# A change to a kernel

A Trainium2 kernel in raw Bass. Each change is traced through the code before it is run; then its result is given, and at the end why.

## The inputs

From the reference program:

~~~python
kernel_name = 'mk_decoder_postln_d1_seqx_r8_eb2bc0'
~~~

The reference program's inputs, by name, type and shape:

~~~text
x: float32 [2, 256, 512]
ctx_4096: float32 [2, 512, 512]
L0_attn_w_attn: float32 [512, 1536]
L0_attn_b_attn: float32 [1536]
L0_attn_w_proj: float32 [512, 512]
L0_attn_b_proj: float32 [512]
L0_xattn_Wq: float32 [512, 4096]
L0_xattn_Wk: float32 [512, 1024]
L0_xattn_Wv: float32 [512, 1024]
L0_xattn_Wo: float32 [4096, 512]
L0_xattn_q_norm_w: float32 [128]
L0_xattn_k_norm_w: float32 [128]
L0_ffn_up: float32 [16, 32, 128]
L0_ffn_down: float32 [16, 128, 32]
L0_ffn_perm: int32 [512]
~~~

## The kernel

This version passes the check below. Parts that the changes do not touch are left out, as marked.

~~~python
from contextlib import ExitStack
import concourse.bass as bass
from concourse import mybir
P = 128
ALU = mybir.AluOpType
ACT = mybir.ActivationFunctionType
AX = mybir.AxisListType
F32 = mybir.dt.float32
F32R = mybir.dt.float32r
I32 = mybir.dt.int32
B, S, D = 2, 256, 512
TOK = B * S
TT = TOK // P
KT = D // P
C = 512
CT = C // P
# ... lines 17 to 21 left out
XH, KVH, HD = 32, 8, 128
GRP = XH // KVH
KEYS = C + S
KTL = KEYS // P
HALF = KEYS // 2
X_SCALE = float(HD) ** -0.5
RMS_EPS = 1e-6
FH, FD, FM = 16, 32, 128
HPT = P // FD
def three_passes(nc, out, a_hi, a_lo, b_hi, b_lo, first, last):
    nc.tensor.matmul(out, a_hi, b_hi, start=first, stop=False)
    nc.tensor.matmul(out, a_hi, b_lo, start=False, stop=False)
    return nc.tensor.matmul(out, a_lo, b_hi, start=False, stop=last)
def f32(ap):
    return ap.bitcast(F32)
class Tensors:
    def __init__(self, nc, ctx):
        self.nc, self.ctx = nc, ctx
    def sb(self, name, shape, dt=F32):
        return self.ctx.enter_context(self.nc.sbuf_tensor(name, shape, dt))
    def sem(self, name):
        return self.ctx.enter_context(self.nc.semaphore(name))
HB = SA_HEADS * B
PER_TILE = P // SA_DIM
LT = S // P
# ... lines 47 to 52 stand in the diff
    order = [("S", 0), ("W", 5), ("V", 0), ("E", (0, 0)), ("V", 1), ("E", (0, 1)), ("V", 2), ("E", (0, 2)), ("CT", 0), ("CX", 0), ("V", 3),
             ("E", (0, 3)), ("R", (0, 0)), ("W", 6), ("R", (0, 1))]
    q = 0
    def parts(count):
        nonlocal q
        for _ in range(count):
            n, r = divmod(q, PARTS)
            if r in (1, 3) and n >= 1:
                order.append(("KT", (n - 1, r // 2)))
            if r == 5 and n + 1 < B * CT:
                order.append(("CT", n + 1))
            order.append(("part", (n, r)))
            if r in (1, 3) and n >= 1:
                order.append(("KX", (n - 1, r // 2)))
            if r == 5 and n + 1 < B * CT:
                order.append(("CX", n + 1))
            q += 1
# ... lines 70 to 105 left out
    order += [("Y", 2), ("Y", 3), ("LN", 2)]
    parts(1)
    order += [("X1", 2), ("LN", 3)]
    parts(1)
# ... lines 110 to 119 stand in the diff
    with ExitStack() as ctx:
        t = Tensors(nc, ctx)
        xT_hi, xT_lo = k.x1_hi, k.x1_lo
# ... lines 123 to 131 stand in the diff
        cols = t.sb("cols", [P, NCOLS])
        nw = t.sb("nw", [P, 1])
        even = t.sb("even", [P, 1])
        odd = t.sb("odd", [P, 1])
# ... lines 136 to 144 stand in the diff
        rinv = t.sb("rinv_self", [P, 2, QUAD, 2])
        stats = t.sb("stats1", [P, TT, 6])
# ... lines 147 to 154 stand in the diff
        k_ms = t.sb("k_ms", [P, KVH])
# ... lines 156 to 163 stand in the diff
        w_in = [t.sem(f"w_in{i}") for i in range(KT)]
# ... lines 165 to 168 left out
        qk_ps, q_out, k_out = t.sem("qk_ps"), t.sem("q_out"), t.sem("k_out")
# ... lines 170 to 173 left out
        p_made, rinv_made, norm_made = t.sem("p_made_self"), t.sem("rinv_made_self"), t.sem("norm_made_self")
# ... lines 175 to 181 left out
        ct_ps, ct_hi, ct_lo = t.sem("ct_ps"), t.sem("ct_hi"), t.sem("ct_lo")
# ... lines 183 to 189 stand in the diff
        block = ctx.enter_context(nc.Block())
        ORDER = order_of_work()
        GH = KVH // 2
        RING, GROUPS = (4, 7), (5, 6)
# ... lines 194 to 201 stand in the diff
                continue
            place[what, a] = at, before[at]
            before[at] = what, a
        def bank_of(what, a):
            if what == "part":
                a = (a[0], a[1] - a[1] % 2)
# ... lines 208 to 213 stand in the diff
        def split_of(p, i):
            if p < 7:
                return w_hi[:, SLOT[p], i, :], w_lo[:, SLOT[p], i, :]
            return k.wq_hi[:, i, :], k.wq_lo[:, i, :]
        @block.sync
        def _(sp):
# ... lines 220 to 247 left out
            for n in range(ROWS):
# ... lines 249 to 254 left out
                if n == B * CT + LT:
                    sp.wait_ge(k_store, 16 * n)
# ... lines 257 to 263 stand in the diff
        @block.gpsimd
        def _(pool):
            nc.gpsimd.memset(ident[:], 0.0).then_inc(const, 1)
            nc.gpsimd.iota(rel, [[1, S]], base=-P, channel_multiplier=-1,
# ... lines 268 to 303 left out
            for what, a in ORDER:
# ... lines 305 to 312 left out
                elif what == "part":
                    n, r = a
                    if r in (3, 5) and n < ROWS:
                        g = r // 2 - 1
# ... lines 317 to 322 stand in the diff
                        .then_inc(rstd_made, 1)
        @block.scalar
        def _(act):
            def weights_hi(p, i):
                act.wait_ge(w_in[i], 16 * (p + 1))
                nc.scalar.activation(split_of(p, i)[0], w_raw[:, i, :], ACT.Copy).then_inc(w_his, 1)
# ... lines 329 to 332 left out
            def exponentials(c, i):
                act.wait_ge(s_half, QUAD * c + i + 1)
                act.wait_ge(s_out, QUAD * c + i + 1)
                for qt, (a, e) in enumerate(((0, P), (P, 3 * P))):
                    nc.scalar.activation(s_sb[:, c % 2, i, a:e], s_sb[:, c % 2, i, a:e], ACT.Exp,
                                         bias=nm[:, c % 2, i, qt:qt + 1], scale=-1.0,
                                         accum_out=rsum[:, c % 2, i, qt:qt + 1]).then_inc(p_made, 1)
            def attention_hi(n):
                b, m, _ = QUADS[2 * n]
                act.wait_ge(o_ps, n + 1)
                nc.scalar.activation(xT_hi[:, m, b * S:(b + 1) * S], bank[:, bank_of("PV", n), 0:S], ACT.Identity,
                                     bias=cols[:, 2 * KT + m:2 * KT + m + 1]).then_inc(at_hi, 1)
            def keys_transposed(n, g):
                act.wait_ge(kt_ps, 2 * n + g + 1)
                if n >= 1:
                    act.wait_ge(k_store, 16 * n)
# ... lines 349 to 354 stand in the diff
                    act.wait_ge(g_ps, 4 * n + g + 1)
                    if n >= 1:
                        act.wait_ge(kt_ps, 2 * n + g - 1)
                    nc.scalar.activation(k_rows[:, w, :].rearrange("p h e -> p (h e)"),
                                         bank[:, bank_of("part", (n, 2 * g)), :], ACT.Copy).then_inc(kg_out, 1)
# ... lines 360 to 388 left out
            for what, a in ORDER:
# ... lines 390 to 413 left out
                elif what == "part":
                    part(*a)
                elif what == "XT":
                    act.wait_ge(x1t_ps, a + 1)
# ... lines 418 to 426 stand in the diff
            nc.vector.memset(minus_half[:], -0.5).then_inc(mask, 1)
# ... lines 428 to 431 left out
            nc.vector.tensor_scalar(odd[:], even[:], -1.0, -SA_SCALE, ALU.mult, ALU.add).then_inc(mask, 1)
# ... lines 433 to 438 left out
                nc.vector.tensor_tensor(cT_lo[:, n % 2, :, :], bank[:, bank_of("CT", n), :].rearrange("p (k t) -> p k t", k=KT),
                                        f32(cT_hi[:, n % 2, :, :]), ALU.subtract).then_inc(ct_lo, 1)
# ... lines 441 to 453 left out
            def take_transposed(c, i):
                if c == 0 and i == 0:
                    dve.wait_ge(xb_made, TT)
                dve.wait_ge(pt_ps, QUAD * c + i + 1)
                nc.vector.tensor_copy(pT[:, c % 2, i, :], bank[:, bank_of("T", (c, i)), 0:3 * P]).then_inc(pt_out, 1)
            def attention_lo(n):
                b, m, _ = QUADS[2 * n]
                w = slice(b * S, (b + 1) * S)
                dve.wait_ge(at_hi, n + 1)
# ... lines 463 to 477 stand in the diff
                    g = r // 2 - 1
                    dve.wait_ge(ksq_made, 2 * n + g + 1)
                    nc.vector.tensor_reduce(k_ss[:, GH * g:GH * (g + 1)], k_sq[:], AX.X, ALU.add).then_inc(kss_made, 1)
                    w = slice(GH * g, GH * (g + 1))
# ... lines 482 to 494 stand in the diff
                                        f32(xT_hi[:, :, tokens(j)]), ALU.subtract).then_inc(xt_lo, 1)
# ... lines 496 to 511 left out
            for what, a in ORDER:
# ... lines 513 to 527 left out
                elif what == "LN":
# ... lines 529 to 536 left out
                    nc.vector.tensor_scalar(var[:, a:a + 1], mv[:, a, 1:2], LN_EPS, None, ALU.add).then_inc(var_made, 1)
                elif what == "XT":
                    dve.wait_ge(x1t_hi, a + 1)
                    nc.vector.tensor_tensor(xT_lo[:, :, tokens(a)],
                                            bank[:, bank_of("XT", a), :].rearrange("p (k t) -> p k t", k=KT),
                                            f32(xT_hi[:, :, tokens(a)]), ALU.subtract).then_inc(x1t_lo, 1)
                elif what == "X1":
# ... lines 544 to 550 stand in the diff
                        nc.vector.tensor_tensor_reduce(out=k.q_sq[:, a, w], in0=bank[:, a, w], in1=k.q[:, a, w],
                                                       scale=1.0, scalar=0.0, op0=ALU.mult, op1=ALU.add,
                                                       accum_out=k.q_ss[:, a * GRP + g:a * GRP + g + 1])\
                            .then_inc(ss_part, 1)
        @block.tensor
        def _(pe):
            def drained(what, a):
                held, i = place[what, a][1]
                if held == "V":
                    pe.wait_ge(v_out, 2 * (i + 1))
                elif held == "T":
                    pe.wait_ge(pt_out, QUAD * i[0] + i[1] + 1)
                elif held == "PV":
                    pe.wait_ge(at_lo, i + 1)
                elif held == "CT":
                    pe.wait_ge(ct_lo, i + 1)
                elif held == "KT":
# ... lines 568 to 579 stand in the diff
                for i in range(KT):
                    last = nc.tensor.transpose(bank[:, j, tokens(i)], x[:, j, i * P:(i + 1) * P], ident[:])
# ... lines 582 to 606 left out
            def scores(c):
                b, m, odds = QUADS[c]
                keys = kT_odd if odds else kT_even
                if c >= 1:
                    pe.wait_ge(s_out, QUAD * c)
                if c < NQ // 2:
                    pe.wait_ge(k_out, m + 1)
                    pe.wait_ge(k_odd_out, m + 1)
                for qt in range(LT):
                    for i in range(QUAD):
                        r = slice(32 * i, 32 * (i + 1))
                        last = nc.tensor.matmul(bank[:, i, qt * P:(2 * qt + 1) * P],
                                                qT[r, m, b * S + qt * P:b * S + (qt + 1) * P],
                                                keys[r, m, b * S:b * S + (qt + 1) * P], start=True, stop=True)
                        if qt == LT - 1:
                            last.then_inc(s_ps, 1)
# ... lines 623 to 626 left out
                    last = nc.tensor.transpose(bank[:, bank_of("T", (c, i)), tokens(j)], s_sb[:, c % 2, i, tokens(j)], ident[:])
# ... lines 628 to 645 left out
                    last = nc.tensor.transpose(bank[:, bank_of("CT", n), tokens(i)], c_raw[:, tokens(i)], ident[:])
# ... lines 647 to 651 left out
                    last = nc.tensor.transpose(bank[:, bank_of("KT", (n, g)), tokens(h)], k_rows[:, GH * g + h, :], ident[:])
# ... lines 653 to 677 left out
            for what, a in ORDER:
# ... lines 679 to 700 left out
                elif what == "XT":
                    pe.wait_ge(x1_made, a + 1)
                    drained("XT", a)
                    for i in range(KT):
                        last = nc.tensor.transpose(bank[:, bank_of("XT", a), tokens(i)], x[:, a, i * P:(i + 1) * P], ident[:])
                    last.then_inc(x1t_ps, 1)
                elif what == "Q":
                    pe.wait_ge(x1t_lo, a + 1)
# ... lines 709 to 720 stand in the diff
FILLERS = ((("W", 2), ("QT", 2), ("QT", 3), ("W", 3)),
           (("Q", 0), None, None, ("Q", 1)),
           (("Q", 2), ("QT", 0), ("QT", 1), ("W", 0)),
# ... lines 724 to 728 left out
class Turn:
    BEFORE = 2
    EACH = UNITS * KTL + 2 * TT + TT
    def __init__(self, i, first=False, more=True, ahead=True):
        self.i, self.first, self.more, self.ahead = i, first, more, ahead
        begin, shift = (self.BEFORE, 0) if first else (self.BEFORE - 2 + self.EACH * i, self.BEFORE - 2)
        shift = self.BEFORE if first else shift
        self.use, self.bank = {}, {}
# ... lines 737 to 756 left out
        order = [("T", 0), ("S", 0), ("T", 1), f[0], f[1], ("T", 2), ("O", 0), ("S", 1), ("T", 3), ("O", 1),
                 ("S", 2), ("T", 4), ("O", 2), ("S", 3), ("T", 5), ("O", 3), f[2], f[3], ("O", 4), ("O", 5)]
# ... lines 759 to 763 left out
        order = [("T", 0), ("T", 1), ("E", 0), f[0], f[1], ("T", 2), ("T", 3), ("E", 1), ("T", 4), ("E", 2),
                 ("T", 5), ("E", 3), f[2], f[3], ("O", 0)]
        return [e for e in order if e is not None and (e[0] != "E" or self.scored(s))]
    def vector_order(self, s):
        f = self.fillers(s)
        order = [("T", 0), ("M", 0), ("T", 1), ("I", 0), f[0], f[1], ("T", 2), ("M", 1), ("T", 3), ("M", 2), ("I", 1),
# ... lines 770 to 772 left out
        return [e for e in order if e is not None and (e[0] not in "MI" or self.scored(s))]
assert Turn.EACH % RING == 0
def cross_attention(nc, d, k):
# ... lines 776 to 820 stand in the diff
                                                       t.sem("x2_made"))
# ... lines 822 to 833 left out
        def first_bank(use):
            return 4 + use % RING
# ... lines 836 to 842 left out
        def columns(b):
            return slice(2 * b * GRP, 2 * (b + 1) * GRP)
        @block.sync
        def _(sp):
            wq_view = d["Wq"].rearrange("(k p) (h n) -> h p k n", p=P, n=D)
            wo_view = d["Wo"].rearrange("(h g p) n -> h p g n", p=HD, g=GRP)
            def load_keys(b, i):
                sp.dma_start(k_raw[b][:], k.kT_dram[i, :, b * KEYS:(b + 1) * KEYS]).then_inc(k_in[b], 16)
            def load_values(b, i):
                sp.dma_start(v_raw[:, b, :], k.v_dram[i, :, b * KEYS:(b + 1) * KEYS]).then_inc(v_in[b], 16)
            def load_wq(i):
                sp.dma_start(wq_raw[:], wq_view[i, :, :, :]).then_inc(wq_in, 16)
# ... lines 855 to 861 stand in the diff
            load_wq(1)
            load_wo(0)
            sp.wait_ge(k_split, 2)
            load_keys(0, 1)
            sp.wait_ge(v_split, 2)
            load_values(0, 1)
            sp.wait_ge(k_split, 4)
            load_keys(1, 1)
            sp.wait_ge(wq_split, PIECE)
# ... lines 871 to 896 left out
        def _(pool):
# ... lines 898 to 922 left out
            def inverse_rms(b, i):
                pool.wait_ge(ms_made, 2 * i + b - 1)
                nc.gpsimd.tensor_tensor(q_inv[:, columns(b)], q_ms[:, columns(b)], minus_half[:, columns(b)], ALU.pow)\
                    .then_inc(inv_made, 1)
            def norm(n, s):
# ... lines 928 to 940 stand in the diff
            nc.gpsimd.tensor_tensor(q_inv[:, columns(1)], q_ms[:, columns(1)], minus_half[:, columns(1)], ALU.pow)\
                .then_inc(first_inv, 1)
            pool.wait_ge(first_q_ps, 2)
# ... lines 944 to 1006 left out
        def _(act):
# ... lines 1008 to 1010 left out
            def split_queries(tt, use, at):
                act.wait_ge(ring_full, use + 1)
                nc.scalar.activation(qT_hi[:, :, tt * P:(tt + 1) * P], bank[:, at, :].rearrange("p (g t) -> p g t", g=GRP),
                                     ACT.Copy).then_inc(qt_his, 1)
            def exponentials(n, u, j, at):
                s = UT * (u % 2) + j
                act.wait_ge(nm_made, n + 1)
# ... lines 1018 to 1031 stand in the diff
            def body(turn):
                i = turn.i
# ... lines 1034 to 1052 left out
        def _(dve):
# ... lines 1054 to 1072 left out
            def split_queries(tt, i, at):
                dve.wait_ge(qt_his, TT * i + tt + 1)
                w = slice(tt * P, (tt + 1) * P)
                nc.vector.tensor_tensor(qT_lo[:, :, w], bank[:, at, :].rearrange("p (g t) -> p g t", g=GRP),
                                        f32(qT_hi[:, :, w]), ALU.subtract).then_inc(ring_out, 1)
            def shift(n, u, j, at):
                s = UT * (u % 2) + j
                dve.wait_ge(s_full, n + 1)
                nc.vector.reduce_max(mx[:, s:s + 1], bank[:, at:at + 2, 0:HALF], AX.XY)\
                    .then_inc(mx_made, 1)
                dve.wait_ge(mx_made, n + 1)
                nc.vector.tensor_scalar(nm[:, s:s + 1], mx[:, s:s + 1], q_rms[:, column(u, j)], -1.0,
                                        ALU.mult, ALU.mult).then_inc(nm_made, 1)
            def invert_sum(n, u, j):
                s = UT * (u % 2) + j
                dve.wait_ge(exp_made, n + 1)
                nc.vector.reciprocal(rinv[:, s:s + 1], rsum[:, s:s + 1]).then_inc(rinv_made, 1)
# ... lines 1090 to 1104 stand in the diff
                nc.vector.bn_aggr(k.mv[:, 0, i, :], k.stats[:, i, :]).then_inc(x_mv, 1)
                dve.wait_ge(x_mv, i + 1)
                nc.vector.tensor_scalar(k.var[:, i:i + 1], k.mv[:, 0, i, 1:2], LN_EPS, None, ALU.add).then_inc(var_made, 1)
            def normalise(i):
# ... lines 1109 to 1122 stand in the diff
                    w = slice(g * HD, (g + 1) * HD)
                    nc.vector.tensor_tensor_reduce(out=q_sq[:, 2 + r, w], in0=bank[:, FIRST_Q[r], w], in1=q[:, 2 + r, w],
                                                   scale=1.0, scalar=0.0, op0=ALU.mult, op1=ALU.add,
                                                   accum_out=q_ss[:, (2 + r) * GRP + g:(2 + r) * GRP + g + 1])\
                        .then_inc(first_ss, 1)
            dve.wait_ge(first_ss, 2 * GRP)
# ... lines 1129 to 1176 left out
        def _(pe):
# ... lines 1178 to 1186 left out
            def transposed_queries(tt, i, use, at, first=False):
                if not first:
                    pe.wait_ge(q_out, TT * i + tt + 1 - TT)
                elif tt >= 2:
                    pe.wait_ge(first_q_out, tt - 1)
                if not (first and use < RING):
                    ring_free(use)
# ... lines 1194 to 1204 stand in the diff
                        last = nc.tensor.matmul(bank[:, at + c, 0:HALF], a_hi[:, g, w],
                                                k_part[:, b, c * HALF:(c + 1) * HALF], start=start, stop=stop)
                last.then_inc(s_full, 1)
            def output(tt, i, use, at):
                pe.wait_ge(o_out, UNITS * i + 2 * (tt // 2) + 2)
                w = slice(tt * P, (tt + 1) * P)
                ring_free(use)
                for g in range(GRP):
# ... lines 1213 to 1231 stand in the diff
                    u, b = (s + 1) % UNITS, s // 2
                    for what, a in turn.tensor_order(s):
                        use, at = turn.use.get((s, what, a)), turn.bank.get((s, what, a))
                        if what == "S":
                            if turn.first and s == 0 and a < 2:
                                pe.wait_ge(first_ss, GRP * (a + 1))
# ... lines 1238 to 1282 left out
def feed_forward(nc, d, k):
    with ExitStack() as ctx:
# ... lines 1285 to 1289 left out
        xT_hi = t.sb("x2T_hi", [P, KT, TOK], F32R)
        xT_lo = t.sb("x2T_lo", [P, KT, TOK], F32R)
# ... lines 1292 to 1298 left out
        shift = t.sb("ln_shift", [P, TT])
        yT_hi = t.sb("yT_hi", [P, KT, TOK], F32R)
        yT_lo = t.sb("yT_lo", [P, KT, TOK], F32R)
        x, bank, ident, gather, scatter = k.x, k.bank, k.ident, k.gather, k.scatter
# ... lines 1303 to 1316 left out
        def tokens(j):
            return slice(j * P, (j + 1) * P)
# ... lines 1319 to 1413 left out
        def _(pe):
# ... lines 1415 to 1487 left out
            scatter_group(2, range(TT))
# ... lines 1489 to 1494 stand in the diff
        k = Kept()
        k.x = t.sb("x_rows", [P, TT, D])
        k.x1_hi = t.sb("x1_hi", [P, KT, TOK], F32R)
        k.x1_lo = t.sb("x1_lo", [P, KT, TOK], F32R)
        k.wq_raw = t.sb("wq_raw", [P, KT, D])
        k.wq_hi = t.sb("wq_hi", [P, KT, D], F32R)
        k.wq_lo = t.sb("wq_lo", [P, KT, D], F32R)
        k.q = t.sb("q_rows", [P, TT, D])
        k.q_sq = t.sb("q_sq", [P, TT, D])
        k.k_raw0 = t.sb("xk_raw0", [P, KEYS])
        k.k_in = [t.sem("xk_in0"), t.sem("xk_in1")]
        k.k_store, k.v_store = t.sem("k_store"), t.sem("v_store")
        k.q_ss = t.sb("q_ss", [P, TT * GRP])
        k.q_ms = t.sb("q_ms", [P, TT * GRP])
        k.q_inv = t.sb("q_inv", [P, TT * GRP])
        k.q_rms = t.sb("q_rms", [P, TT * GRP])
        k.minus_half = t.sb("minus_half", [P, TT * GRP])
# ... lines 1512 to 1514 left out
        k.rstd = t.sb("rstd", [P, 2 * TT])
# ... lines 1516 to 1526 stand in the diff
        "Wv": "L0_xattn_Wv", "Wo": "L0_xattn_Wo", "q_norm": "L0_xattn_q_norm_w", "k_norm": "L0_xattn_k_norm_w",
# ... lines 1528 to 1541 left out
~~~

## The check

Each version is built for the chip and then run in the instruction-level simulator with its race detector on. The run must end, and the outputs must be finite and agree with the reference within bounds. A version can fail by a data race, a semaphore race, a deadlock, NaN or inf, wrong values, a read of memory that it has not written, or a refusal by the build. The simulator fills memory that was never written with NaN and refuses most reads of bytes that still belong to an earlier tile.

## Change 1, to the kernel above

~~~diff
--- before.py
+++ after.py
@@ -47,6 +47,7 @@
 ROWS = B * (CT + LT)
 PARTS = 8
 QUAD = 4
+UT = 4
 QUADS = [(b, m, odd) for b in range(B) for m in range(KT) for odd in range(2)]
 NQ = len(QUADS)
 def order_of_work():
@@ -110,10 +111,30 @@
     order += [("XT", 2), ("X1", 3)]
     parts(max(0, (B * CT + 2) * PARTS - q))
     order += [("XT", 3), ("W", 8)]
-    parts(ROWS * PARTS - q)
+    parts(2)
     order.append(("Q", 0))
-    parts(5)
-    order.append(("Q", 1))
+    parts(2)
+    order += [("Q", 1), ("QM", 0)]
+    for i in range(2):
+        parts(1)
+        order.append(("QT", i))
+    parts(2)
+    order.append(("QM", 1))
+    parts(2)
+    order.append(("KS", 0))
+    for j in range(UT):
+        order.append(("XS", j))
+        parts(1)
+        order.append(("XM", j))
+        if j > 0:
+            order.append(("XI", j - 1))
+        order.append(("XE", j))
+    parts(1)
+    order.append(("XI", UT - 1))
+    parts(max(0, ROWS * PARTS - q))
+    parts(4)
+    order.append(("Q", 2))
+    parts(1)
     assert q == ROWS * PARTS + 5
     return order
 def self_attention_and_keys(nc, d, k):
@@ -123,9 +144,9 @@
         w_raw = k.wq_raw
         w_hi = t.sb("w_hi", [P, 4, KT, D], F32R)
         w_lo = t.sb("w_lo", [P, 4, KT, D], F32R)
+        qT, kT_even, kT_odd, bias, s_sb, pT, cT_hi, cT_lo = k.of_first_stage
         SLOT = (0, 1, 2, 3, 0, 1, 2)
         ON_VECTOR, ON_POOL = (0, 1, 2, 4, 6, 8), (3, 5, 7)
-        kT_odd = t.sb("kT_odd", [P, KT, TOK])
         padded = [v[:].rearrange("p t (g e) -> p t g e", e=2 * SA_DIM) for v in (k.q_sq, k.q)]
         NCOLS = 3 * KT + 2
         col_rows = t.sb("col_rows", [NCOLS, P])
@@ -136,9 +157,6 @@
         even_bias = t.sb("even_bias", [P, KT])
         minus_half = k.minus_half
         c_raw, rel = k.k_raw0[:, 0:D], k.k_raw0[:, D:D + S]
-        bias = t.sb("alibi", [P, QUAD, S])
-        s_sb = t.sb("s_self", [P, 2, QUAD, 3 * P])
-        pT = t.sb("pT_self", [P, 2, QUAD, 3 * P])
         proj_bias = pT[:, 0, 0:2, :].rearrange("p i t -> p (i t)")[:, 0:D]
         nm = t.sb("nm_self", [P, 2, QUAD, 2])
         rsum = t.sb("rsum_self", [P, 2, QUAD, 2])
@@ -147,8 +165,6 @@
         mv = t.sb("mv1", [P, TT, 2])
         var = t.sb("var1", [P, TT])
         rstd = t.sb("rstd1", [P, TT])
-        cT_hi = t.sb("cT_hi", [P, 2, KT, P], F32R)
-        cT_lo = t.sb("cT_lo", [P, 2, KT, P], F32R)
         k_rows = t.sb("k_rows", [P, KVH, HD])
         k_sq = t.sb("k_sq", [P, KVH // 2, HD])
         k_ss = t.sb("k_ss", [P, KVH])
@@ -156,8 +172,6 @@
         k_inv = t.sb("k_inv", [P, KVH])
         kT_st = t.sb("kT_st", [P, KVH, P])
         v_st = t.sb("v_st", [P, KVH, HD])
-        qT = t.sb("qT", [P, KT, TOK])
-        kT_even = t.sb("kT_even", [P, KT, TOK])
         x, bank, ident = k.x, k.bank, k.ident
         bias_in, proj_bias_in = t.sem("bias_in"), t.sem("proj_bias_in")
         x_in = [t.sem(f"x_in{j}") for j in range(TT)]
@@ -183,7 +197,7 @@
         g_ps = t.sem("group_ps")
         kg_out, ksq_made, kss_made, kms_made = t.sem("kg_out"), t.sem("ksq_made"), t.sem("kss_made"), t.sem("kms_made")
         kinv_made, knrm_made = t.sem("kinv_made"), t.sem("knrm_made")
-        vg_out = t.sem("vg_out")
+        vg_out, vg_late = t.sem("vg_out"), t.sem("vg_late")
         kt_ps, kt_out = t.sem("kt_ps"), t.sem("kt_out")
         q_ps, q_rows_out, ss_part = t.sem("q_ps_cross"), t.sem("q_rows_out"), t.sem("ss_part1")
         k_store, v_store = k.k_store, k.v_store
@@ -194,8 +208,8 @@
         before = {4: ("V", 0), 7: ("V", 3), 5: ("V", 1), 6: ("V", 2)}
         place = {}
         for what, a in ORDER:
-            if what in ("T", "PV", "CT", "KT", "XT"):
-                at = RING[sum(1 for e in place if e[0] in ("T", "PV", "CT", "KT", "XT")) % 2]
+            if what in ("T", "PV", "CT", "KT", "XT", "QT"):
+                at = RING[sum(1 for e in place if e[0] in ("T", "PV", "CT", "KT", "XT", "QT")) % 2]
             elif what == "Y" or what == "part" and a[1] % 2 == 0 and a[0] < ROWS:
                 at = GROUPS[sum(1 for e in place if e[0] in ("Y", "part")) % 2]
             else:
@@ -208,6 +222,11 @@
             return place[what, a][0]
         def tokens(j):
             return slice(j * P, (j + 1) * P)
+        def half_keys(p):
+            return slice(p * HALF, (p + 1) * HALF)
+        def first_tile(j):
+            g, tt = j // 2, j % 2
+            return g, tt, slice(tt * GRP + g, tt * GRP + g + 1)
         def rows_of(n):
             b, j = (n % B, n // B) if n < B * CT else ((n - B * CT) // LT, CT + (n - B * CT) % LT)
             return b * KTL + j
@@ -257,7 +276,10 @@
                     sp.wait_ge(bias_made, QUAD * NQ)
                     sp.wait_ge(ct_ps, B * CT)
                     sp.dma_start(k.k_raw0[:], k.kT_dram[0, :, 0:KEYS]).then_inc(k.k_in[0], 16)
-                sp.wait_ge(vg_out, 2 * n + 2)
+                    sp.wait_ge(v_store, 16 * n)
+                    sp.dma_start(k.v_raw[:, 0, :], k.v_dram[0, :, 0:KEYS]).then_inc(k.v_in[0], 16)
+                sp.wait_ge(vg_out, n + 1)
+                sp.wait_ge(vg_late, n + 1)
                 sp.dma_start(v_view[:, :, rows_of(n), :], v_st[:]).then_inc(v_store, 16)
                 sp.wait_ge(kt_out, 2 * n + 2)
                 sp.dma_start(k_view[:, :, rows_of(n), :], kT_st[:]).then_inc(k_store, 16)
@@ -317,6 +339,17 @@
                         w = slice(GH * g, GH * (g + 1))
                         pool.wait_ge(kms_made, 2 * n + g + 1)
                         nc.gpsimd.tensor_tensor(k_inv[:, w], k_ms[:, w], minus_half[:, w], ALU.pow).then_inc(kinv_made, 1)
+                        pool.wait_ge(kinv_made, 2 * n + g + 1)
+                        nc.gpsimd.tensor_tensor(k_rows[:, w, :], k_rows[:, w, :], k_inv[:, w].rearrange("p (h a) -> p h a", a=1)
+                                                .to_broadcast([P, GH, HD]), ALU.mult).then_inc(knrm_made, 1)
+                elif what == "QM" and a == 0:
+                    pool.wait_ge(k.first_ms, 1)
+                    nc.gpsimd.tensor_tensor(k.q_inv[:, 0:2 * GRP], k.q_ms[:, 0:2 * GRP], minus_half[:, 0:2 * GRP], ALU.pow)\
+                        .then_inc(k.first_inv, 1)
+                elif what == "XI":
+                    pool.wait_ge(k.rinv_made, a + 1)
+                    nc.gpsimd.tensor_scalar(k.prob[:, a, :], k.prob[:, a, :], k.rinv[:, a:a + 1], 1.0, ALU.mult, ALU.mult)\
+                        .then_inc(k.prob_made, 1)
                 elif what == "LN":
                     pool.wait_ge(var_made, a + 1)
                     nc.gpsimd.tensor_tensor(rstd[:, a:a + 1], var[:, a:a + 1], minus_half[:, 0:1], ALU.pow)\
@@ -349,6 +382,12 @@
                 nc.scalar.activation(kT_st[:, GH * g:GH * (g + 1), :].rearrange("p h e -> p (h e)"),
                                      bank[:, bank_of("KT", (n, g)), :], ACT.Copy, scale=nw[:]).then_inc(kt_out, 1)
             def part(n, r):
+                if r == 0 and n >= 1:
+                    act.wait_ge(g_ps, 4 * n)
+                    if n >= 2:
+                        act.wait_ge(v_store, 16 * (n - 1))
+                    nc.scalar.activation(v_st[:, GH:KVH, :].rearrange("p h e -> p (h e)"),
+                                         bank[:, bank_of("part", (n - 1, 6)), :], ACT.Copy).then_inc(vg_late, 1)
                 if r in (2, 4) and n < ROWS:
                     g = r // 2 - 1
                     w = slice(GH * g, GH * (g + 1))
@@ -418,9 +457,25 @@
                     nc.scalar.activation(xT_hi[:, :, tokens(a)],
                                          bank[:, bank_of("XT", a), :].rearrange("p (k t) -> p k t", k=KT), ACT.Copy)\
                         .then_inc(x1t_hi, 1)
-                elif what == "Q":
+                elif what == "Q" and a < 2:
                     act.wait_ge(q_ps, a + 1)
                     nc.scalar.activation(k.q[:, a, :], bank[:, a, :], ACT.Copy).then_inc(q_rows_out, 1)
+                elif what == "QT":
+                    act.wait_ge(k.ring_full, a + 1)
+                    nc.scalar.activation(k.qT_hi[:, :, tokens(a)],
+                                         bank[:, bank_of("QT", a), :].rearrange("p (g t) -> p g t", g=GRP), ACT.Copy)\
+                        .then_inc(k.qt_his, 1)
+                elif what == "KS":
+                    act.wait_ge(k.k_in[0], 16)
+                    for p in range(2):
+                        nc.scalar.activation(k.k_hi[:, 0, half_keys(p)], k.k_raw0[:, half_keys(p)], ACT.Copy)\
+                            .then_inc(k.first_hi, 1)
+                elif what == "XE":
+                    act.wait_ge(k.nm_made, a + 1)
+                    at = 2 * (a % 2)
+                    nc.scalar.activation(k.prob[:, a, :].rearrange("p (a e) -> p a e", a=2), bank[:, at:at + 2, 0:HALF],
+                                         ACT.Exp, bias=k.nm[:, a:a + 1], scale=k.q_rms[:, first_tile(a)[2]],
+                                         accum_out=k.rsum[:, a:a + 1]).then_inc(k.exp_made, 1)
         @block.vector
         def _(dve):
             nc.vector.memset(even[:], 0.0).then_inc(mask, 1)
@@ -463,15 +518,13 @@
                 nc.vector.scalar_tensor_tensor(out=xT_lo[:, m, w], in0=bank[:, bank_of("PV", n), 0:S],
                                                scalar=cols[:, 2 * KT + m:2 * KT + m + 1], in1=f32(xT_hi[:, m, w]),
                                                op0=ALU.add, op1=ALU.subtract).then_inc(at_lo, 1)
-            def take_values(n, g):
-                dve.wait_ge(g_ps, 4 * n + g + 3)
+            def take_values(n):
+                dve.wait_ge(g_ps, 4 * n + 3)
                 if n >= 1:
                     dve.wait_ge(v_store, 16 * n)
-                nc.vector.tensor_copy(v_st[:, GH * g:GH * (g + 1), :].rearrange("p h e -> p (h e)"),
-                                      bank[:, bank_of("part", (n, 4 + 2 * g)), :]).then_inc(vg_out, 1)
+                nc.vector.tensor_copy(v_st[:, 0:GH, :].rearrange("p h e -> p (h e)"),
+                                      bank[:, bank_of("part", (n, 4)), :]).then_inc(vg_out, 1)
             def part(n, r):
-                if r == 0 and n >= 1:
-                    take_values(n - 1, 1)
                 if n == ROWS:
                     return
                 if r in (3, 5):
@@ -482,13 +535,7 @@
                     dve.wait_ge(kss_made, 2 * n + g + 1)
                     nc.vector.tensor_scalar(k_ms[:, w], k_ss[:, w], 1.0 / HD, RMS_EPS, ALU.mult, ALU.add).then_inc(kms_made, 1)
                 if r == 6:
-                    take_values(n, 0)
-                if r in (5, 7):
-                    g = r // 2 - 2
-                    w = slice(GH * g, GH * (g + 1))
-                    dve.wait_ge(kinv_made, 2 * n + g + 1)
-                    nc.vector.tensor_tensor(k_rows[:, w, :], k_rows[:, w, :], k_inv[:, w].rearrange("p (h a) -> p h a", a=1)
-                                            .to_broadcast([P, GH, HD]), ALU.mult).then_inc(knrm_made, 1)
+                    take_values(n)
             for j in range(TT):
                 dve.wait_ge(xt_hi, j + 1)
                 nc.vector.tensor_tensor(xT_lo[:, :, tokens(j)], bank[:, j, :].rearrange("p (k t) -> p k t", k=KT),
@@ -544,7 +591,36 @@
                     dve.wait_ge(rstd_made, a + 1)
                     nc.vector.tensor_scalar(x[:, a, :], x[:, a, :], mv[:, a, 0:1], rstd[:, a:a + 1],
                                             ALU.subtract, ALU.mult).then_inc(x1_made, 1)
-                elif what == "Q":
+                elif what == "QT":
+                    dve.wait_ge(k.qt_his, a + 1)
+                    nc.vector.tensor_tensor(k.qT_lo[:, :, tokens(a)],
+                                            bank[:, bank_of("QT", a), :].rearrange("p (g t) -> p g t", g=GRP),
+                                            f32(k.qT_hi[:, :, tokens(a)]), ALU.subtract).then_inc(k.ring_out, 1)
+                elif what == "QM" and a == 0:
+                    dve.wait_ge(ss_part, 2 * GRP)
+                    nc.vector.tensor_scalar(k.q_ms[:, 0:2 * GRP], k.q_ss[:, 0:2 * GRP], 1.0 / HD, RMS_EPS, ALU.mult, ALU.add)\
+                        .then_inc(k.first_ms, 1)
+                elif what == "QM":
+                    dve.wait_ge(k.first_inv, 1)
+                    nc.vector.tensor_scalar(k.q_rms[:, 0:2 * GRP], k.q_inv[:, 0:2 * GRP], X_SCALE, None, ALU.mult)\
+                        .then_inc(k.first_rms, 1)
+                    dve.wait_ge(k.first_rms, 1)
+                elif what == "KS":
+                    for p in range(2):
+                        dve.wait_ge(k.first_hi, p + 1)
+                        nc.vector.tensor_tensor(k.k_lo[:, 0, half_keys(p)], k.k_raw0[:, half_keys(p)],
+                                                f32(k.k_hi[:, 0, half_keys(p)]), ALU.subtract).then_inc(k.k_split, 1)
+                elif what == "XM":
+                    at = 2 * (a % 2)
+                    dve.wait_ge(k.s_full, a + 1)
+                    nc.vector.reduce_max(k.mx[:, a:a + 1], bank[:, at:at + 2, 0:HALF], AX.XY).then_inc(k.mx_made, 1)
+                    dve.wait_ge(k.mx_made, a + 1)
+                    nc.vector.tensor_scalar(k.nm[:, a:a + 1], k.mx[:, a:a + 1], k.q_rms[:, first_tile(a)[2]], -1.0,
+                                            ALU.mult, ALU.mult).then_inc(k.nm_made, 1)
+                elif what == "XI":
+                    dve.wait_ge(k.exp_made, a + 1)
+                    nc.vector.reciprocal(k.rinv[:, a:a + 1], k.rsum[:, a:a + 1]).then_inc(k.rinv_made, 1)
+                elif what == "Q" and a < 2:
                     dve.wait_ge(q_rows_out, a + 1)
                     for g in range(GRP):
                         w = slice(g * HD, (g + 1) * HD)
@@ -568,12 +644,16 @@
                     pe.wait_ge(kt_out, 2 * i[0] + i[1] + 1)
                 elif held == "XT":
                     pe.wait_ge(x1t_lo, i + 1)
+                elif held == "QT":
+                    pe.wait_ge(k.ring_out, i + 1)
                 elif held == "Y":
                     pe.wait_ge(y_sum, i + 1)
                 elif i[1] < 4:
                     pe.wait_ge(kg_out, 2 * i[0] + i[1] // 2 + 1)
+                elif i[1] == 4:
+                    pe.wait_ge(vg_out, i[0] + 1)
                 else:
-                    pe.wait_ge(vg_out, 2 * i[0] + i[1] // 2 - 1)
+                    pe.wait_ge(vg_late, i[0] + 1)
             pe.wait_ge(const, 4)
             for j in range(TT):
                 pe.wait_ge(x_in[j], 16)
@@ -709,12 +789,34 @@
                     if a == 0:
                         pe.wait_ge(s_out, QUAD * NQ)
                         pe.wait_ge(w_los, 6 * KT)
+                    if a == 2:
+                        pe.wait_ge(k.exp_made, 3)
+                    at = a % 2
                     for i in range(KT):
-                        last = three_passes(nc, bank[:, a, :], xT_hi[:, i, tokens(a)], xT_lo[:, i, tokens(a)],
+                        last = three_passes(nc, bank[:, at, :], xT_hi[:, i, tokens(a)], xT_lo[:, i, tokens(a)],
                                             k.wq_hi[:, i, :], k.wq_lo[:, i, :], i == 0, i == KT - 1)
-                    last.then_inc(q_ps, 1)
+                    last.then_inc(q_ps if a < 2 else k.first_q_ps, 1)
+                elif what == "QT":
+                    pe.wait_ge(q_rows_out, a + 1)
+                    drained("QT", a)
+                    for g in range(GRP):
+                        last = nc.tensor.transpose(bank[:, bank_of("QT", a), tokens(g)], k.q[:, a, g * HD:(g + 1) * HD], ident[:])
+                    last.then_inc(k.ring_full, 1)
+                elif what == "XS":
+                    g, tt, _ = first_tile(a)
+                    if a == 0:
+                        pe.wait_ge(k.ring_out, 2)
+                        pe.wait_ge(k.k_split, 2)
+                        pe.wait_ge(ss_part, 2 * GRP)
+                    elif a >= 2:
+                        pe.wait_ge(k.exp_made, a - 1)
+                    for a_hi, k_part, start, stop in ((k.qT_hi, k.k_hi, True, False), (k.qT_hi, k.k_lo, False, False),
+                                                      (k.qT_lo, k.k_hi, False, True)):
+                        for p in range(2):
+                            last = nc.tensor.matmul(bank[:, 2 * (a % 2) + p, 0:HALF], a_hi[:, g, tokens(tt)],
+                                                    k_part[:, 0, half_keys(p)], start=start, stop=stop)
+                    last.then_inc(k.s_full, 1)
 UNITS = 2 * B
-UT = 4
 TILES = UNITS * UT
 PIECE = 4
 RING = 3
@@ -776,45 +878,35 @@
     with ExitStack() as ctx:
         t = Tensors(nc, ctx)
         k_raw = (k.k_raw0, t.sb("xk_raw1", [P, KEYS]))
-        v_raw = t.sb("xv_raw", [P, B, KEYS])
-        k_hi = t.sb("xk_hi", [P, B, KEYS], F32R)
-        k_lo = t.sb("xk_lo", [P, B, KEYS], F32R)
         v_hi = t.sb("xv_hi", [P, B, KEYS], F32R)
         v_lo = t.sb("xv_lo", [P, B, KEYS], F32R)
         wq_raw, wq_hi, wq_lo = k.wq_raw, k.wq_hi, k.wq_lo
-        wo_raw = t.sb("wo_raw", [P, GRP, D])
         wo_hi = t.sb("wo_hi", [P, GRP, D], F32R)
         wo_lo = t.sb("wo_lo", [P, GRP, D], F32R)
         q, q_sq, q_ss, q_ms, q_inv, q_rms, minus_half = k.q, k.q_sq, k.q_ss, k.q_ms, k.q_inv, k.q_rms, k.minus_half
-        qT_hi = t.sb("qT_hi", [P, GRP, TOK], F32R)
-        qT_lo = t.sb("qT_lo", [P, GRP, TOK], F32R)
-        prob = t.sb("prob", [P, 2 * UT, KEYS])
-        mx = t.sb("x_mx", [P, 2 * UT])
-        nm = t.sb("x_nm", [P, 2 * UT])
-        rsum = t.sb("x_rsum", [P, 2 * UT])
-        rinv = t.sb("x_rinv", [P, 2 * UT])
         pT_hi = t.sb("pT_hi", [P, KTL, UT * P], F32R)
         pT_lo = t.sb("pT_lo", [P, KTL, UT * P], F32R)
         oT_hi = t.sb("oT_hi", [P, GRP, TOK], F32R)
         oT_lo = t.sb("oT_lo", [P, GRP, TOK], F32R)
+        wo_raw = t.sb("wo_raw", [P, GRP, D])
         x, bank, ident = k.x, k.bank, k.ident
-        k_in = k.k_in
-        v_in = [t.sem("xv_in0"), t.sem("xv_in1")]
+        qT_hi, qT_lo, k_hi, k_lo, v_raw = k.qT_hi, k.qT_lo, k.k_hi, k.k_lo, k.v_raw
+        prob, mx, nm, rsum, rinv = k.prob, k.mx, k.nm, k.rsum, k.rinv
+        k_in, v_in = k.k_in, k.v_in
         wq_in, wo_in = t.sem("wq_in"), t.sem("wo_in")
         piece_hi = t.sem("piece_hi")
-        k_split, v_split, wq_split, wo_split = t.sem("xk_split"), t.sem("xv_split"), t.sem("wq_split"), t.sem("wo_split")
-        ring_full = t.sem("ring_full")
-        ring_out = t.sem("ring_out")
-        q_out, qt_his = t.sem("xq_out"), t.sem("qt_his")
+        k_split, ring_full, ring_out = k.k_split, k.ring_full, k.ring_out
+        v_split, wq_split, wo_split = t.sem("xv_split"), t.sem("wq_split"), t.sem("wo_split")
+        q_out, qt_his = t.sem("xq_out"), k.qt_his
         ss_part, ms_made = t.sem("ss_part"), t.sem("ms_made")
-        first_ss, first_ms = t.sem("first_ss"), t.sem("first_ms")
-        first_hi, first_inv, first_rms = t.sem("first_keys_hi"), t.sem("first_inv"), t.sem("first_rms")
-        first_q_ps, first_q_out = t.sem("first_q_ps"), t.sem("first_q_out")
+        first_ss, first_ms = t.sem("first_ss"), k.first_ms
+        first_inv, first_rms = k.first_inv, k.first_rms
+        first_q_ps, first_q_out = k.first_q_ps, t.sem("first_q_out")
         FIRST_Q = (0, 3)
-        flag, begun = t.sb("flag", [P, 1]), t.sem("begun")
+        flag, begun = k.flag, t.sem("begun")
         inv_made, rms_made = t.sem("inv_made"), t.sem("rms_made")
-        s_full, mx_made, nm_made = t.sem("s_full"), t.sem("x_mx_made"), t.sem("x_nm_made")
-        exp_made, rinv_made, prob_made = t.sem("exp_made"), t.sem("x_rinv_made"), t.sem("prob_made")
+        s_full, mx_made, nm_made = k.s_full, k.mx_made, k.nm_made
+        exp_made, rinv_made, prob_made = k.exp_made, k.rinv_made, k.prob_made
         pt_his = t.sem("pt_his")
         o_full, o_his, o_out = t.sem("o_full"), t.sem("o_his"), t.sem("o_out")
         x_stats, x_mv, var_made, rstd_made, x2_made = (t.sem("x_stats"), t.sem("x_mv"), t.sem("x_var"), t.sem("x_rstd"),
@@ -855,7 +947,6 @@
             def load_wo(i):
                 sp.dma_start(wo_raw[:], wo_view[i, :, :, :]).then_inc(wo_in, 16)
             sp.wait_ge(k.v_store, 16 * ROWS)
-            load_values(0, 0)
             sp.wait_ge(k.k_store, 16 * ROWS)
             load_keys(1, 0)
             load_values(1, 0)
@@ -928,13 +1019,8 @@
                 wait_alone(rinv_made, n + 1)
                 nc.gpsimd.tensor_scalar(prob[:, s, :], prob[:, s, :], rinv[:, s:s + 1], 1.0, ALU.mult, ALU.mult)\
                     .then_inc(prob_made, 1)
-            pool.wait_ge(first_ms, 1)
-            nc.gpsimd.tensor_tensor(q_inv[:, columns(0)], q_ms[:, columns(0)], minus_half[:, columns(0)], ALU.pow)\
-                .then_inc(first_inv, 1)
             for p in range(2):
                 values(0, p, 0, p)
-            for j in range(UT):
-                norm(j, j)
             for p in range(2):
                 keys(1, p, 0, 2 + p)
             pool.wait_ge(first_ms, 2)
@@ -1018,14 +1104,6 @@
                 nc.scalar.activation(prob[:, s, :].rearrange("p (a e) -> p a e", a=2),
                                      bank[:, at:at + 2, 0:HALF], ACT.Exp, bias=nm[:, s:s + 1],
                                      scale=q_rms[:, column(u, j)], accum_out=rsum[:, s:s + 1]).then_inc(exp_made, 1)
-            for tt in range(2):
-                split_queries(tt, tt, first_bank(tt))
-            act.wait_ge(k_in[0], 16)
-            for p in range(2):
-                w = slice(p * HALF, (p + 1) * HALF)
-                nc.scalar.activation(k_hi[:, 0, w], k_raw[0][:, w], ACT.Copy).then_inc(first_hi, 1)
-            for j in range(UT):
-                exponentials(j, 0, j, 2 * j)
             for r in range(2):
                 act.wait_ge(first_q_ps, r + 1)
                 nc.scalar.activation(q[:, 2 + r, :], bank[:, FIRST_Q[r], :], ACT.Copy).then_inc(first_q_out, 1)
@@ -1090,15 +1168,6 @@
             def add_output(tt, use, at):
                 dve.wait_ge(ring_full, use + 1)
                 nc.vector.tensor_tensor(x[:, tt, :], bank[:, at, :], x[:, tt, :], ALU.add).then_inc(ring_out, 1)
-            nc.vector.tensor_scalar(q_ms[:, columns(0)], q_ss[:, columns(0)], 1.0 / HD, RMS_EPS, ALU.mult, ALU.add)\
-                .then_inc(first_ms, 1)
-            for tt in range(2):
-                split_queries(tt, 0, first_bank(tt))
-            for p in range(2):
-                w = slice(p * HALF, (p + 1) * HALF)
-                dve.wait_ge(first_hi, p + 1)
-                nc.vector.tensor_tensor(k_lo[:, 0, w], k_raw[0][:, w], f32(k_hi[:, 0, w]), ALU.subtract)\
-                    .then_inc(k_split, 1)
             def statistics(i):
                 nc.vector.bn_stats(k.stats[:, i, :], x[:, i, :]).then_inc(x_stats, 1)
                 dve.wait_ge(x_stats, i + 1)
@@ -1109,14 +1178,6 @@
                 dve.wait_ge(rstd_made, i + 1)
                 nc.vector.tensor_scalar(x[:, i, :], x[:, i, :], k.mv[:, 0, i, 0:1], k.rstd[:, i:i + 1],
                                         ALU.subtract, ALU.mult).then_inc(x2_made, 1)
-            dve.wait_ge(first_inv, 1)
-            nc.vector.tensor_scalar(q_rms[:, columns(0)], q_inv[:, columns(0)], X_SCALE, None, ALU.mult).then_inc(first_rms, 1)
-            dve.wait_ge(first_rms, 1)
-            for j in range(UT + 1):
-                if j < UT:
-                    shift(j, 0, j, 2 * j)
-                if j > 0:
-                    invert_sum(j - 1, 0, j - 1)
             for r in range(2):
                 dve.wait_ge(first_q_out, r + 1)
                 for g in range(GRP):
@@ -1194,11 +1255,10 @@
                 for g in range(GRP):
                     last = nc.tensor.transpose(bank[:, at, g * P:(g + 1) * P], q[:, tt, g * HD:(g + 1) * HD], ident[:])
                 last.then_inc(ring_full, 1)
-            def scores(n, u, j, at, early=False):
+            def scores(n, u, j, at):
                 g, tt = tile_of(u, j)
                 b, w = u // 2, slice(tt * P, (tt + 1) * P)
-                if not early:
-                    pe.wait_ge(exp_made, n - 1)
+                pe.wait_ge(exp_made, n - 1)
                 for a_hi, k_part, start, stop in ((qT_hi, k_hi, True, False), (qT_hi, k_lo, False, False),
                                                   (qT_lo, k_hi, False, True)):
                     for c in range(2):
@@ -1213,19 +1273,12 @@
                     last = three_passes(nc, bank[:, at, :], oT_hi[:, g, w], oT_lo[:, g, w],
                                         wo_hi[:, g, :], wo_lo[:, g, :], g == 0, g == GRP - 1)
                 last.then_inc(ring_full, 1)
-            for tt in range(2):
-                transposed_queries(tt, 0, tt, first_bank(tt), first=True)
-            pe.wait_ge(ring_out, Turn.BEFORE)
-            pe.wait_ge(k_split, 2)
-            for j in range(UT):
-                scores(j, 0, j, 2 * j, early=True)
-            for r in range(2):
-                pe.wait_ge(exp_made, r + 1)
-                w = slice((2 + r) * P, (3 + r) * P)
-                for m in range(KT):
-                    last = three_passes(nc, bank[:, FIRST_Q[r], :], k.x1_hi[:, m, w], k.x1_lo[:, m, w],
-                                        wq_hi[:, m, :], wq_lo[:, m, :], m == 0, m == KT - 1)
-                last.then_inc(first_q_ps, 1)
+            pe.wait_ge(exp_made, UT)
+            w = slice(3 * P, 4 * P)
+            for m in range(KT):
+                last = three_passes(nc, bank[:, FIRST_Q[1], :], k.x1_hi[:, m, w], k.x1_lo[:, m, w],
+                                    wq_hi[:, m, :], wq_lo[:, m, :], m == 0, m == KT - 1)
+            last.then_inc(first_q_ps, 1)
             def body(turn):
                 i = turn.i
                 for s in range(UNITS):
@@ -1489,6 +1542,32 @@
             scatter_group(3, range(TT))
 class Kept:
     pass
+def handed_on(nc, k, ctx):
+    t = Tensors(nc, ctx)
+    with ExitStack() as early:
+        first = Tensors(nc, early)
+        k.of_first_stage = (first.sb("qT", [P, KT, TOK]), first.sb("kT_even", [P, KT, TOK]),
+                            first.sb("kT_odd", [P, KT, TOK]), first.sb("alibi", [P, QUAD, S]),
+                            first.sb("s_self", [P, 2, QUAD, 3 * P]), first.sb("pT_self", [P, 2, QUAD, 3 * P]),
+                            first.sb("cT_hi", [P, 2, KT, P], F32R), first.sb("cT_lo", [P, 2, KT, P], F32R))
+    k.qT_hi = t.sb("qT_hi", [P, GRP, TOK], F32R)
+    k.qT_lo = t.sb("qT_lo", [P, GRP, TOK], F32R)
+    k.k_hi = t.sb("xk_hi", [P, B, KEYS], F32R)
+    k.k_lo = t.sb("xk_lo", [P, B, KEYS], F32R)
+    k.prob = t.sb("prob", [P, 2 * UT, KEYS])
+    k.v_raw = t.sb("xv_raw", [P, B, KEYS])
+    k.mx = t.sb("x_mx", [P, 2 * UT])
+    k.nm = t.sb("x_nm", [P, 2 * UT])
+    k.rsum = t.sb("x_rsum", [P, 2 * UT])
+    k.rinv = t.sb("x_rinv", [P, 2 * UT])
+    t.sb("rest_of_first_stage", [P, 4 * KT * P - B * KEYS - 8 * UT])
+    k.v_in = [t.sem("xv_in0"), t.sem("xv_in1")]
+    k.ring_full, k.ring_out, k.qt_his = t.sem("ring_full"), t.sem("ring_out"), t.sem("qt_his")
+    k.k_split, k.first_hi = t.sem("xk_split"), t.sem("first_keys_hi")
+    k.first_ms, k.first_inv, k.first_rms = t.sem("first_ms"), t.sem("first_inv"), t.sem("first_rms")
+    k.first_q_ps = t.sem("first_q_ps")
+    k.s_full, k.mx_made, k.nm_made = t.sem("s_full"), t.sem("x_mx_made"), t.sem("x_nm_made")
+    k.exp_made, k.rinv_made, k.prob_made = t.sem("exp_made"), t.sem("x_rinv_made"), t.sem("prob_made")
 def build(nc, d):
     with ExitStack() as ctx:
         t = Tensors(nc, ctx)
@@ -1516,11 +1595,14 @@
         k.gather = k.wq_hi
         k.scatter = k.wq_lo
         k.ident = t.sb("ident", [P, P])
+        k.flag = t.sb("flag", [P, 1])
         k.bank = ctx.enter_context(nc.psum_tensor("bank", [P, 8, 512], F32))
         k.kT_dram = nc.dram_tensor("kT_by_head", [KVH, HD, B * KEYS], F32, kind="Internal").ap()
         k.v_dram = nc.dram_tensor("v_by_head", [KVH, P, B * KEYS], F32, kind="Internal").ap()
-        self_attention_and_keys(nc, d, k)
-        cross_attention(nc, d, k)
+        with ExitStack() as both:
+            handed_on(nc, k, both)
+            self_attention_and_keys(nc, d, k)
+            cross_attention(nc, d, k)
         feed_forward(nc, d, k)
 _INS = {"x": "x", "ctx": "ctx_4096", "w_attn": "L0_attn_w_attn", "b_attn": "L0_attn_b_attn",
         "w_proj": "L0_attn_w_proj", "b_proj": "L0_attn_b_proj", "Wq": "L0_xattn_Wq", "Wk": "L0_xattn_Wk",
~~~

### Trace

1. Hunks in order.
- `UT` moves up. `order_of_work` gains QM, QT, KS, XS, XM, XI, XE and ("Q", 2).
- `qT, kT_even, kT_odd, bias, s_sb, pT, cT_hi, cT_lo` come from `k.of_first_stage`.
- `vg_late` is new. QT joins ring banks 4 and 7.
- SP: an early load of `k.v_raw[:, 0, :]`, and new value-store waits.
- Pool: takes the `k_rows` normalisation, QM 0 and XI.
- ACT: copies the upper half of `v_st`; QT, KS, XE.
- DVE: `take_values` loses its second half; QT, QM, KS, XM, XI.
- PE: `drained` cases, Q 2 in bank 0, QT, XS in banks 0 to 3.
- Cross attention loses the matching prologue and borrows buffers and semaphores; `wo_raw` is allocated last.
- `handed_on` overlays new buffers on old ones; `k.flag` moves to `build`.

2. Order assert. After `parts(max(0, (B * CT + 2) * PARTS - q))`, q is 80 (if it was not above). Then 2 gives 82, Q0, 84, Q1 and QM0, 86 with the QTs, 88, QM1, 90, KS, four XS parts 94, 95, the `max` term 96, 4 more 100, Q2, 101 = 96+5. The assert holds, and would also hold for an entry up to 81.

3. Overlay, in 4-byte elements.
- Old: qT 0–2048, kT_even –4096, kT_odd –6144, alibi –7168, s_self –10240, pT_self –13312, cT_hi –14336, cT_lo –15360.
- New: qT_hi –2048, qT_lo –4096, k_hi –5632, k_lo –7168, prob –13312, v_raw –14848, four [P,8] –14880, filler 2048−1536−32 = 480 –15360.
- Both end at 15360, so the first stage's own tensors do not collide with the new set, assuming the allocator reuses released space in order.

4. Are old bytes still read when the new ones are written?
- qT_hi: ACT waits `k.ring_full`. The PE issues QT after Q0, which waits `s_out` QUAD*NQ. The Trainium skill's TensorE page says matmuls complete in program order, so every score read of qT and kT is over.
- qT_lo and k_hi follow on the same chain; k_lo over alibi needs the bias readers done, which `s_out` 64 covers.
- prob[0..3] is exactly s_self. XE waits `nm_made`, behind `s_full`, behind PE transposes issued earlier. This closes.
- v_raw[0] occupies 13312–14080, in cT_hi. SP first waits k_store 160 and `v_store` 16*10. Rows 0 to 9 are then fully stored, and context rows 0 to 7 were the last cT readers. `mx` at 14848 lies in cT_lo slot 1 and is written after s_full, also past row 7.

5. Early load contents. `v_dram[0, :, 0:KEYS]` holds b=0, rows n = 0,2,4,6,8,9. All are under 10, so v_store 160 covers them. The wait comes before row 10's store is issued, so no later increment can fill it. `v_in[0]` is incremented once, replacing `load_values(0, 0)`.

6. Value staging counts. Row n: DVE gives vg_out n+1. ACT at part (n+1, 0) waits g_ps 4(n+1) and gives vg_late n+1. The last trip is part (12, 0) for row 11, present because q runs to 101. Overwrite protection: at n=5, ACT writes row 4's upper half after v_store 64, i.e. rows 0 to 3 stored. For n=1 there is nothing to protect. SP waits both counters before the store. `drained` for (n,4) uses vg_out n+1 and for (n,6) vg_late n+1; PE part (n,2) comes after ACT's part (n,0). Could the move to ACT make a cycle with Y? The consumer keeps its old position in ORDER; the Y placement lies partly in left-out lines, so that much stays unseen.

7. `k_rows` on Pool. It waits `kinv_made` 2n+g+1 between its own instructions. That follows kms, kss and ksq, so the square's input has been read. The GPSIMD page warns only about a different core's partitions; the wait covers it anyway. ACT's next overwrite waits kt_ps 2n+g−1, which follows the transpose of the same half in row n−1. The operands are fp32 in SBUF, legal there.

8. PSUM banks 0 to 3.
- XS 0 writes banks 0, 1 after `ss_part` 8: both Q tiles read by DVE, and ACT's copy came before.
- XS 1 writes 2, 3, free since `s_out` 64.
- XS 2 waits exp_made 1 and XS 3 waits 2, and each exp follows DVE's reduction through nm_made.
- Q 2 writes bank 0 after exp_made 3. The cross-stage tile writes bank 3 after exp_made 4. `FIRST_Q = (0, 3)` matches and first_q_ps totals 2.
- Is any Q 2 read missing in stage one? ACT and DVE both test `a < 2`; cross attention does the copy.

9. Ring. QT uses bank 4 or 7, whose earlier holder is waited for by `drained("QT", a)`; a later holder waits ring_out i+1. Cross attention starts at use 2 with ring_out already 2, equal to `Turn.BEFORE`.

10. Deadlock at KS. ACT waits k_in[0]. SP at n=10 needs k_store 160, so KT (9,1), which sits at part (10,3), q=83. KS is at q=90. XS 0 then needs k_split 2, from KS on DVE just earlier. XI j−1 on DVE needs XE j−1, issued a trip earlier on ACT; Pool XI needs only rinv. No cycle.

11. Scalars. QM 0: DVE q_ms after ss_part 8, Pool q_inv after first_ms 1. QM 1: q_rms after first_inv 1, then DVE waits first_rms. XM and XE read q_rms only later. XE's column is tt*4+g, matching q_ss index `a * GRP + g`. `tile_of` is left out, so its agreement with `first_tile` is not visible. Each row of mx, nm, rsum and rinv is written before it is read.

12. Removed prologue. Final counts stay: ring_full 2, ring_out 2, qt_his 2, k_split 2, first_ms 1, s_full, exp_made and prob_made 4. Later waits (k_split 4, first_ms 2) continue from these.

13. First-stage stores can still run as cross attention starts. kT_st begins near element 18181 past the shared set: 16384 for weights, about 260 small, 1024+512. Cross attention: k_raw1 768, v 3072, wo_hi/lo 4096, pT 6144, oT 4096 = 18176, then wo_raw. So wo_raw is what lies over kT_st and v_st, and SP loads it only after `v_store` and `k_store` 16*ROWS.

14. Space in cross attention, bytes. Kept large 65536 + 3072; k_raw1 3072; v 12288; wo 24576; pT 24576; oT 16384; shared 61440: 210944. Small ones: five of 64 = 320, ident 512, stats, mv, var, rstd and flag roughly 200 to 260. About 212030, against about 208 KiB. The first stage grows only by flag. It fits, with under 1 KiB to spare and a few declarations left out.

15. Weighing. No fault is found. The riskiest new access is the DMA into `k.v_raw[:, 0, :]` over cT_hi, closed by `sp.wait_ge(v_store, 16 * n)`. The remaining doubt is tight SBUF space, the unseen Y placement, and use of handles after their context closed. The version is expected to pass.

Verdict before the run: it passes the check (chance of passing: 80 in 100).

### Result

The version passed the check.

## Why change 1 passed

A near version failed with a data race:

~~~text
RaceCondition: Single-core race (core 0)
WRITE(flag) without proper synchronization with prior op READ(v_st) that updates v_store to 192, but this WRITE only waited on v_store >= 176. The prior op is SDMA packets on HWDGE queue of SP (qSPDynamicHW) engines 0,1,2,3,4,5,6,7,8,9,10,11,12,13,14,15 (#76 on engine 0).
Prior Instruction I-206 :  SP DMACopy wait:S[vg_late]>=12 out=[dt.float32@v_by_head_set+1408:[[1536, 128], [196608, 8], [1, 128]]] in=[dt.float32@v_st_set:[[1024, 128], [128, 8], [1, 128]]] queue=qSPDynamicHW mode=Copy oob_is_err=True cce_op=AluOpType.bypass single_packet=False ant_dge_precooked=True  update:S[v_store]+=16
[cut]
~~~

From that version to this one:

~~~diff
--- before.py
+++ after.py
@@ -882,5 +882,4 @@
         v_lo = t.sb("xv_lo", [P, B, KEYS], F32R)
         wq_raw, wq_hi, wq_lo = k.wq_raw, k.wq_hi, k.wq_lo
-        wo_raw = t.sb("wo_raw", [P, GRP, D])
         wo_hi = t.sb("wo_hi", [P, GRP, D], F32R)
         wo_lo = t.sb("wo_lo", [P, GRP, D], F32R)
@@ -890,4 +889,5 @@
         oT_hi = t.sb("oT_hi", [P, GRP, TOK], F32R)
         oT_lo = t.sb("oT_lo", [P, GRP, TOK], F32R)
+        wo_raw = t.sb("wo_raw", [P, GRP, D])
         x, bank, ident = k.x, k.bank, k.ident
         qT_hi, qT_lo, k_hi, k_lo, v_raw = k.qT_hi, k.qT_lo, k.k_hi, k.k_lo, k.v_raw
@@ -904,5 +904,5 @@
         first_q_ps, first_q_out = k.first_q_ps, t.sem("first_q_out")
         FIRST_Q = (0, 3)
-        flag, begun = t.sb("flag", [P, 1]), t.sem("begun")
+        flag, begun = k.flag, t.sem("begun")
         inv_made, rms_made = t.sem("inv_made"), t.sem("rms_made")
         s_full, mx_made, nm_made = k.s_full, k.mx_made, k.nm_made
@@ -947,7 +947,7 @@
             def load_wo(i):
                 sp.dma_start(wo_raw[:], wo_view[i, :, :, :]).then_inc(wo_in, 16)
+            sp.wait_ge(k.v_store, 16 * ROWS)
             sp.wait_ge(k.k_store, 16 * ROWS)
             load_keys(1, 0)
-            sp.wait_ge(k.v_store, 16 * ROWS)
             load_values(1, 0)
             load_wq(1)
@@ -1596,4 +1596,5 @@
         k.scatter = k.wq_lo
         k.ident = t.sb("ident", [P, P])
+        k.flag = t.sb("flag", [P, 1])
         k.bank = ctx.enter_context(nc.psum_tensor("bank", [P, 8, 512], F32))
         k.kT_dram = nc.dram_tensor("kT_by_head", [KVH, HD, B * KEYS], F32, kind="Internal").ap()
~~~

The weakest place is the SBUF that cross attention reuses while the first stage's last store still reads it. Counted in 4-byte elements past the shared set, and ignoring any allocator padding, `v_st` covers about 19205 to 20229.

Cross attention's own large tensors total 18176 + 2048 for `wo_raw` = 20224, wherever `wo_raw` stands. In the near version `flag`, allocated next among the printed lines, would start at 20224, inside the tail of `v_st`. The message names that pair: WRITE(flag) waited only for `v_store >= 176`, while I-206, the DMA that reads `v_st`, raises it to 192. The instruction that writes `flag` is not printed.

`k.flag = t.sb("flag", [P, 1])` in `build` keeps the word outside the reused region, so that write needs no wait on the store.

Moving `wo_raw` last puts it at 18176 to 20224, over `kT_st` and nearly all of `v_st`, while `oT_lo` ends below `kT_st`. Only SP fills `wo_raw`, in `load_wo`, after `sp.wait_ge(k.v_store, 16 * ROWS)` and `sp.wait_ge(k.k_store, 16 * ROWS)`, each 192. That move and the swapped waits were not run apart from the `flag` move.

The rule comes from the message: reused bytes that a store still reads need that store complete before a compute instruction writes them, here its full count of 192. The DMA page agrees that only the full increment means the transfer is done.

On a chip. No chip run of this version is shown, and a pass in the simulator leaves that open.

The trace in hindsight. The forecast was right. Step 13 decided it: its 18181 and 18176 recount correctly, and it closes `wo_raw` with both store waits. It did not see that `flag`, placed after 20224, would have met `v_st`; step 14 counts `flag` only as space, and step 15 names the `v_raw` load as riskiest instead. The reasons are therefore partial.

Step 9 compares ring counts but not which old holder sits in the bank of use 2 (4 + 2 = 6).

Steps 6 and 11 left the Y placement and `tile_of` open, both on left-out lines. The pass settles these and the reused handles for the simulator only.

To carry over. When one stage's SBUF is handed to the next while stores may be in flight, lay out every new tensor against the old staging buffers, one-word ones included, and check that each first compute write to bytes that a store may still read is ordered after that store's completion.
